# A change to a kernel

A Trainium2 kernel in raw Bass. Each change is traced through the code before it is run; then its result is given, and at the end why.

## The inputs

The reference program's inputs, by name, type and shape:

~~~text
x: float32 [4, 512, 512]
ctx_512: float32 [4, 512, 128]
L0_xattn_W0: float32 [8, 128, 64]
L0_xattn_a_self0: float32 [8, 64]
L0_xattn_a_neigh0: float32 [8, 64]
L0_xattn_b0: float32 [8, 64]
L0_xattn_W1: float32 [8, 512, 64]
L0_xattn_a_self1: float32 [8, 64]
L0_xattn_a_neigh1: float32 [8, 64]
L0_xattn_b1: float32 [8, 64]
L0_ffn_gate_w: float32 [16, 512]
L0_ffn_expert_up_w: float32 [16, 704, 512]
L0_ffn_expert_down_w: float32 [16, 512, 352]
L0_ffn_shared_up_w: float32 [1408, 512]
L0_ffn_shared_down_w: float32 [512, 704]
~~~

## The kernel

This version passes the check below. Parts that the changes do not touch are left out, as marked.

~~~python
import concourse.bass as bass
from concourse import mybir
from contextlib import ExitStack
def gat_then_experts(nc, x, ctxT, W0, as0, an0, b0, W1, as1, an1, b1, gateT, experts, out):
    f32 = mybir.dt.float32
    ALU = mybir.AluOpType
    ACT = mybir.ActivationFunctionType
    AX = mybir.AxisListType
    i32 = mybir.dt.int32
    f32r = mybir.dt.float32r
    G, N, D = x.shape
    P = 128
    NC = N // P
    H, F_IN, O = W0.shape
    KC = D // P
    TT = G * NC
    R = H * NC
    SLOPE = 0.2
    MASK = 1e10
    EPS = 1e-5
    HP = H // 2
    FEAT = O + 1
    AHEAD_T = 2
    RING = 5
    RING_T = 3
    UNITS = ((0, 0), (1, 0), (0, 1), (2, 0), (1, 1), (3, 0), (2, 1), (3, 1))
    NU = len(UNITS)
    TILES = NU * R
    TAIL = 24
    STEPS = (6, 10)
    EARLY, LAST = (0, 1, 2), 3
    T = G * N
    E = gateT.shape[1]
    NGR, TOPG, TOPK = 4, 2, 4
    EG = E // NGR
    U = experts.shape[0]
    SH = U - E
    DC = 3
    WL = experts.shape[2]
    I = (WL - DC * D) // (2 * KC)
    LASTD = I - (DC - 1) * P
    SS = SH * TT
    RS = T * TOPK // P + E - 1
    ALWAYS = T * TOPK // P
    PAIRS = (RS + 1) // 2
    GATHERS = 4
    AHEAD_G = 5
    RT = 2 * PAIRS + AHEAD_G
    TURNS_FREE = 4
    PADS = P
    UP = KC * 2 * I
    PIECES = ((0, UP // 2), (UP // 2, UP), (UP, WL))
    PARTS = len(PIECES)
    x_v = x.rearrange("g (c p) d -> p (g c) d", p=P)
    ctx = ExitStack()
    with ctx:
        def sb(name, shape, dt=f32):
            return ctx.enter_context(nc.sbuf_tensor(name, shape, dt))
        def pb(name, shape, dt=f32):
            return ctx.enter_context(nc.psum_tensor(name, shape, dt))
        def sem(name):
            return ctx.enter_context(nc.semaphore(name))
# ... lines 63 to 65 left out
        with nc.sbuf_tensor("attention", [P, 4 * WL], f32) as attention:
            pass
        split = ctx.enter_context(nc.sbuf_tensor("split", [P, 4 * WL], f32r))
        with nc.sbuf_tensor("w_stage", [P, 2 * WL], f32) as w_stage:
# ... lines 70 to 72 left out
        def shared_space(cols):
            at[0] += cols
            return attention[:, at[0] - cols:at[0]]
        w1_sb = shared_space(KC * H * O).rearrange("p (k h o) -> p k h o", k=KC, h=H)
        mask_b = shared_space(NC * N).rearrange("p (c n) -> p c n", c=NC)
# ... lines 78 to 83 left out
        with nc.sbuf_tensor("att_bc", [P, 4, H * O], f32) as att_bc:
# ... lines 85 to 94 left out
        FH = NC * H * FEAT
        def with_ones(ap):
            return ap.rearrange("p (c h o) -> p c h o", c=NC, h=H)
        mask_a = shared_space(NC * N).rearrange("p (c n) -> p c n", c=NC)
        feat_odd = with_ones(shared_space(FH))
# ... lines 100 to 112 left out
        t_rows = nc.dram_tensor("t_rows", [2, H, N], f32, kind="Internal").ap()
        with nc.sbuf_tensor("tri", [P, P], f32) as tri:
            pass
        tri_r = sb("tri_r", [P, P], f32r)
        with nc.sbuf_tensor("ones", [P, P], f32) as ones:
# ... lines 118 to 126 left out
        with nc.sbuf_tensor("feat_even", [P, FH], f32) as feat_even:
            pass
        feats = (with_ones(feat_even[:]), feat_odd)
        values = [a[:].rearrange("p (c m) -> p c m", c=NC) for a in (pos, prod)]
        below_zero = neg[:].rearrange("p (c m) -> p c m", c=NC)
# ... lines 132 to 151 left out
        with nc.sbuf_tensor("sq", [P, E, E], f32) as sq:
# ... lines 153 to 166 left out
        ENTRY = H * O // 2
        def entry_part(i, a):
            return entry[:, i, :, a * RT:(a + 1) * RT]
        idx_f = sb("idx_f", [P, RT])
        idx_tab = sb("idx_tab", [P, RT], i32)
# ... lines 172 to 181 left out
        sidx = sb("sidx", [P, 2], i32)
        sg = sb("sg", [P, I])
        hid = sb("hid", [P, I])
        hidT_hi = sb("hidT_hi", [P, DC, P], f32r)
        hidT_lo = sb("hidT_lo", [P, DC, P], f32r)
        up_sb = pos[:, 0:I]
        hidT = neg[:, 0:DC * P].rearrange("p (c q) -> p c q", q=P)
        y_sb = t_sb
        slot_x = [xg[:, 0, :], xg[:, 1, :], x_sb[:, 0, :], x_sb[:, 1, :]]
        zrow = sb("zrow", [PADS, D // 4])
        xn_rows = nc.dram_tensor("xn_rows", [T + PADS, D], f32, kind="Internal").ap()
        def tile_T(t):
            return x_sb[:, t, :].rearrange("p (k q) -> p k q", k=KC)
        def graph_rows(rows, g):
            return rows[g * N:(g + 1) * N, :].rearrange("(c p) d -> p c d", p=P)
        LATE_AT, SOFTMAX_AT, COUNTS_AT, ENTERS_AT = 3, 8, 14, 19
        GATHER_AT = (28, 28, 29, 30)
        LAST_GATES = SS - 3
        tr_ps = pb("tr_ps", [P, 2, NC, P])
        o_ps = pb("o_ps", [P, 2, N])
        f_ps = pb("f_ps", [P, NC, H * O])
        z_ps = f_ps[:, 0:2, :]
        t_ps = f_ps[:, 2, :]
        prep_ps = f_ps[:, 3, :]
        def mix_ps(h):
            return o_ps[:, h % 2, 0:NC * FEAT].rearrange("p (c o) -> p c o", c=NC)
        NORM_IN = {4: (0,), 7: (1, 2)}
        first_step, end_step = [0] * (NU + 1), [0] * (NU + 1)
        norm_step = {}
        for u in range(NU + 1):
            first_step[u] = end_step[u - 1] if u else 0
            for g in NORM_IN.get(u - 1, ()):
                norm_step[g] = first_step[u]
                first_step[u] += NC
            end_step[u] = first_step[u] + (STEPS[UNITS[u][1]] if u < NU else 0)
        unit_of = {gl: u for u, gl in enumerate(UNITS)}
        NORM_TURN_AT = ((1, 3, 5, 7), (1, 3, 5, 7), (25, 27, 29, 31))
        UNIT_ORDER = [(0, 0), (1, 0), (0, 1), (1, 1)] + [(t, v) for t in range(2, TT) for v in range(SH)]
        LOGITS_AT = [tuple(range(2 * s, 2 * s + 2)) for s in range(NC)] + [(2 * NC + c, 3 * NC + c) for c in range(NC)]
        SPLIT_HIGH_AT, SPLIT_LOW_AT = 8, 16
        SHARED_X_AT = (23, 25)
        SPLIT_COLS = [(p, c, min(c + N, b)) for p, (a, b) in enumerate(PIECES) for c in range(a, b, N)]
        TERMS_AT, TURN_AT, TURNED_AT, TURNED_LOW = 12, 13, (1, 3, 5, 7), 6
        FEATURES_AT = ((16, 19, 22, 25), (17, 21, 25, 29))
        EVAC_LAG, BIAS_LAG = 2, 5
        def down_bank(t):
            return f_ps[:, 1 if t == 1 else 2, :]
        def up_bank(n, part):
            if n < SS and n % 2 == 0:
                return tr_ps[:, part, :, :].rearrange("p c q -> p (c q)")[:, 0:I]
            return o_ps[:, part, 0:I]
        def hidden_ps(a, b):
            return f_ps[:, 0, a * P:b * P].rearrange("p (c q) -> p c q", q=P)
        w0_in = sem("w0_in")
        a1_in = sem("a1_in")
# ... lines 237 to 257 left out
        prep_done = sem("prep_done")
        prep_copied = sem("prep_copied")
        bias_added = sem("bias_added")
        slope_ready = sem("slope_ready")
# ... lines 262 to 275 left out
        MC = 7
# ... lines 277 to 315 left out
        def _(sp):
            def load_graph(g):
                sp.dma_start(x_sb[:, NC * g:NC * (g + 1), :], x_v[:, NC * g:NC * (g + 1), :]).then_inc(x_in[g], 16)
# ... lines 319 to 325 left out
            def load_shared(u):
                for p, (a, b) in enumerate(PIECES):
                    if u:
                        sp.wait_ge(raw_in[p], 16 * u)
                    sp.dma_start(w_stage[:, u * WL + a:u * WL + b], experts[E + u, :, a:b]).then_inc(raw_in[p], 16)
            def load_context(g):
                sp.wait_ge(prep_done, end_step[unit_of[g - 1, 0]])
                sp.dma_start(ctx_sb[:], ctxT[g, :, :]).then_inc(ctx_in, 16)
            def rows_out(u):
                sp.wait_ge(prep_copied, first_step[u] + (1 if UNITS[u][1] == 0 else KC + 1))
                sp.dma_start(t_rows[u % 2], st_sb[H:2 * H, :]).then_inc(t_out, 16)
                sp.wait_ge(t_out, 16 * u + 16)
            def row_in(u, h):
                q = H * u + h
                if q >= 2:
                    sp.wait_ge(z_ready, NC * (q - 1))
                sp.dma_start(t_sb[:, q % 2, :], t_rows[u % 2, h, :].partition_broadcast(P)).then_inc(t_in[q % 2], 16)
            def store_sum(g):
                sp.wait_ge(x2_ready, HP * (g + 1))
                sp.dma_start(graph_rows(out, g), x_sb[:, NC * g:NC * (g + 1), :]).then_inc(x2_out[g], 16)
            def store_normal(g):
                sp.wait_ge(xn_ready, NC * (g + 1))
                sp.dma_start(graph_rows(xn_rows, g), x_sb[:, NC * g:NC * (g + 1), :]).then_inc(xn_out[g], 16)
# ... lines 349 to 358 left out
            for u in range(NU):
                for h in range(2 if u == 0 else 0, H):
                    row_in(u, h)
                    if u == 0 and h in (2, 3):
# ... lines 363 to 385 left out
            def load_expert(e, i, n):
                for p, (a, b) in enumerate(PIECES):
                    sp.wait_ge(raw_in[p], 16 * n)
                    sp.sem_inc(sp_waited, 1)
                    sp.wait_ge(lo_ready, PARTS * (n - 2) + p + 1)
                    sp.dma_start(w_stage[:, i * WL + a:i * WL + b],
                                 experts[bass.ds(e, 1), :, a:b].rearrange("a p w -> p (a w)")).then_inc(raw_in[p], 16)
# ... lines 393 to 399 left out
        def _(pool):
            nc.gpsimd.memset(ident[:], 0.0).then_inc(setup_pool, 1)
            pool.wait_ge(setup_pool, 1)
            nc.gpsimd.affine_select(out=ident[:], in_=ident[:], compare_op=ALU.not_equal, fill=1.0,
                                    base=0, pattern=[[-1, P]], channel_multiplier=1).then_inc(consts, 1)
            for ap in feats:
                nc.gpsimd.memset(ap[:, :, :, O:FEAT], 1.0).then_inc(ones_set, 1)
            nc.gpsimd.memset(ones[:], 1.0).then_inc(moe_set, 1)
# ... lines 408 to 420 left out
            def from_max(r):
                pool.wait_ge(e_ready, r + 1)
                nc.gpsimd.tensor_scalar(ring[:, r % RING, :], ring[:, r % RING, :], -1.0, mx[:, r % RING:r % RING + 1],
                                        ALU.mult, ALU.add).then_inc(shifted, 1)
            def w1_product(i):
                if i == 0:
                    pool.wait_ge(a1_in, 32)
                    pool.wait_ge(w1_in, 16 * KC)
                k, n = i // 2, i % 2
                nc.gpsimd.tensor_tensor(w1_products[:, n, k, :], w1_sb[:, k, :, :].rearrange("p h o -> p (h o)"), att_bc[:, 2 + n, :],
                                        ALU.mult).then_inc(products_ready, 1)
            W1_LOW_AT = (17, 19, 21, 23)
            def w1_low_part(k):
                pool.wait_ge(w1_high, k + 1)
                nc.gpsimd.tensor_tensor(w1_lo[:, k, :], w1_sb[:, k, :, :].rearrange("p h o -> p (h o)"), w1_hi[:, k, :].bitcast(f32),
                                        ALU.subtract).then_inc(w1_low, 1)
            def add_residual(p):
                g, l = UNITS[p // HP]
                if l == 0:
                    return
                j = p % HP
                pool.wait_ge(elu_done, p + 1)
                xt = x_sb[:, NC * g:NC * (g + 1), j * P:(j + 1) * P]
                nc.gpsimd.tensor_tensor(xt, xt, values[p % 2], ALU.add).then_inc(x2_ready, 1)
            def add_bias(u, c):
                n = end_step[u] - NC + c
                pool.wait_ge(prep_copied, n + 1)
                if u == 0 and c == 0:
                    pool.wait_ge(b_in, 32)
                biased = feats[u % 2][:, c, :, 0:O]
                nc.gpsimd.tensor_tensor(biased, biased, att_bc[:, UNITS[u][1], :].rearrange("p (h o) -> p h o", h=H), ALU.add).then_inc(bias_added, 1)
            def mask_normalize(g, c):
                t = NC * g + c
                nc.gpsimd.tensor_scalar(masks[g][:, c, :], x_sb[:, t, :], minus_mean[:, t:t + 1],
                                        rstd[:, t:t + 1], ALU.add, ALU.mult).then_inc(mask_step, 1)
            def mask_scale(g, c):
                pool.wait_ge(mask_step, 2 * NC * g + (1, 2, 3, 5)[c])
                nc.gpsimd.tensor_scalar(masks[g][:, c, :], masks[g][:, c, :], -1.0, -MASK, ALU.add, ALU.mult).then_inc(mask_step, 1)
            def make_mask(g, i):
                if i == 0 and g == 1:
                    pool.wait_ge(inverse_ready, 1)
                if i == 0 and g == 2:
                    pool.wait_ge(wa1_ready, 2 * KC)
                    pool.wait_ge(inverse_ready, 2)
                if i == 0 and g == 3:
                    pool.wait_ge(e_ready, R * (unit_of[0, 1] + 1))
                if i < NC:
                    mask_normalize(g, i)
                if i >= 2:
                    mask_scale(g, i - 2)
            def first_split_low(n):
                p, a, b = SPLIT_COLS[n]
                pool.wait_ge(first_high, n + 1)
                low = nc.gpsimd.tensor_tensor(split[:, WL + a:WL + b], w_stage[:, a:b], split[:, a:b].bitcast(f32), ALU.subtract)
                if b == PIECES[p][1]:
                    low.then_inc(lo_ready, 1)
            def shared_x_low(t, i):
                pool.wait_ge(xT_ready, t + 1)
                nc.gpsimd.tensor_tensor(xT_lo[:, i, :, :], tile_T(t), xT_hi[:, i, :, :].bitcast(f32), ALU.subtract).then_inc(xT_split, 1)
            for c in range(NC):
                add_bias(0, c)
            for r in range(TILES + TAIL):
                if r < TILES:
                    from_max(r)
                u, at = (r - BIAS_LAG) // R + 1, (r - BIAS_LAG) % R
                if 1 <= u < NU and at in FEATURES_AT[UNITS[u][1]]:
                    add_bias(u, FEATURES_AT[UNITS[u][1]].index(at))
                for g, a in ((1, 22), (2, 2 * R), (3, 3 * R + 8)):
                    if 0 <= r - a < NC + 2:
                        make_mask(g, r - a)
                if 8 <= r < 8 + 2 * KC:
                    w1_product(r - 8)
                if r in W1_LOW_AT:
                    w1_low_part(W1_LOW_AT.index(r))
                if r % 8 == 3 and 0 <= (r - 19) // 8 < TILES // 8:
                    add_residual((r - 19) // 8)
                n = (r - R * (NU - 1) - SPLIT_LOW_AT) // 2
                if r % 2 == 0 and 0 <= n < len(SPLIT_COLS):
                    first_split_low(n)
                if r in (TILES, TILES + 1):
                    shared_x_low(r - TILES, r - TILES)
            def shared_gate(s):
                pool.wait_ge(silu_done, s + 1)
                if s >= 1:
                    pool.wait_ge(hid_turned, s)
                nc.gpsimd.tensor_tensor(hid[:], sg[:], up_sb, ALU.mult).then_inc(hid_ready, 1)
            def shared_hidden_low(s):
                pool.wait_ge(hidT_ready, s + 1)
                nc.gpsimd.tensor_tensor(hidT_lo[:, 0:DC - 1, :], hidT[:, 0:DC - 1, :], hidT_hi[:, 0:DC - 1, :].bitcast(f32), ALU.subtract)
                nc.gpsimd.tensor_tensor(hidT_lo[0:LASTD, DC - 1, :], hidT[0:LASTD, DC - 1, :],
                                        hidT_hi[0:LASTD, DC - 1, :].bitcast(f32), ALU.subtract).then_inc(hidT_split, 1)
            def add_rows(t, i):
                if t == 0:
                    for g in range(G):
                        pool.wait_ge(x2_out[g], 16)
                if t < TT - 1:
                    pool.wait_ge(sum_copied, t + 1)
                else:
                    pool.wait_ge(y_ready, 1)
                nc.gpsimd.dma_start(out[t * P:(t + 1) * P, :], y_sb[:, i, :], accum_op=ALU.add).then_inc(tile_out[i], 16)
            def shared_step(s):
                if s < LAST_GATES:
                    shared_gate(s)
                if 1 <= s < LAST_GATES:
                    shared_hidden_low(s - 1)
                t = s // 2
                if s % 2 == 0 and 1 <= t < TT - 1:
                    shared_x_low(t + 1, (t + 1) % 2)
                if s % 2 == 0 and t >= 2:
                    add_rows(t - 2, t % 2)
            def gather(r, b, copies, turns):
                pool.wait_ge(turned, turns + TURNS_FREE)
                nc.gpsimd.tensor_copy(gidx[:, b:b + 1], idx_tab[:, bass.ds(r, 1)]).then_inc(idx_copied, 1)
                pool.wait_ge(idx_copied, copies)
                pool.sem_inc(pool_waited, 1)
                nc.gpsimd.indirect_dma_start(slot_x[b], None, xn_rows, bass.IndirectOffsetOnAxis(ap=gidx[:, b:b + 1], axis=0),
                                             bounds_check=T + PADS - 1, oob_is_err=True).then_inc(xg_in[b], 16)
            def scatter(r, i, copies, first=False):
                nc.gpsimd.tensor_copy(sidx[:, i:i + 1], idx_tab[:, bass.ds(r, 1)]).then_inc(idx_copied, 1)
                if not first:
                    pool.wait_ge(added, 16 * r)
                pool.wait_ge(idx_copied, copies)
                pool.wait_ge(y_ready, r + 2)
                pool.sem_inc(pool_waited, 1)
                nc.gpsimd.indirect_dma_start(out, bass.IndirectOffsetOnAxis(ap=sidx[:, i:i + 1], axis=0), y_sb[:, i, :], None,
                                             bounds_check=T + PADS - 1, oob_is_err=True, compute_op=ALU.add).then_inc(added, 16)
# ... lines 547 to 561 left out
            def slot(q, j, first=False):
                r = 4 * q + j
                gather(r + AHEAD_G, (j + AHEAD_G) % GATHERS, 2 * r + 6, r + 2)
                scatter(r, j % 2, 2 * r + 7, first=first and j == 0)
# ... lines 566 to 586 left out
        def _(act):
            def first_deviation():
                act.wait_ge(var_done, 1)
                nc.scalar.activation(rstd[:, 0:NC], rstd[:, 0:NC], ACT.Sqrt).then_inc(std_done, 1)
            def slope_row(q):
                act.wait_ge(t_in[q % 2], 16 * (q // 2 + 1))
                if q >= 1:
                    act.wait_ge(z_ready, NC * q)
                nc.scalar.activation(t_ps, t_sb[:, q % 2, :], ACT.Copy, scale=SLOPE).then_inc(slope_ready, 1)
            def exp_step(r):
                act.wait_ge(T_done, r + 1)
                if r >= RING_T:
                    act.wait_ge(mixed, r - RING_T + 1)
                nc.scalar.activation(eT[:, r % RING_T, :, :], tr_ps[:, r % 2, :, :], ACT.Exp).then_inc(exp_ready, 1)
            def copy_terms(u):
                n = first_step[u] + (0 if UNITS[u][1] == 0 else KC)
                act.wait_ge(prep_done, n + 1)
                if u >= 1:
                    act.wait_ge(t_out, 16 * u)
                nc.scalar.activation(st_sb[:], prep_ps[0:2 * H, :], ACT.Copy).then_inc(prep_copied, 1)
            def copy_columns(u):
                n = first_step[u] + (1 if UNITS[u][1] == 0 else KC + 1)
                act.wait_ge(prep_done, n + 1)
                if u >= 2:
                    act.wait_ge(z_ready, R * (u - 1))
                turned_terms = prep_ps[:, 0:NC * 2 * H].rearrange("p (c h) -> p c h", c=NC)
                nc.scalar.activation(scol[:, u % 2, :, :], turned_terms[:, :, 0:H], ACT.Copy, scale=SLOPE - 1.0).then_inc(prep_copied, 1)
            def copy_turned_h(u, k):
                n = first_step[u] + k
                act.wait_ge(prep_done, n + 1)
                nc.scalar.activation(hT_hi[:, k, :], prep_ps, ACT.Copy).then_inc(turned_high, 1)
            def w1_high_part(k):
                act.wait_ge(w1_in, 16 * KC)
                nc.scalar.activation(w1_hi[:, k, :], w1_sb[:, k, :, :].rearrange("p h o -> p (h o)"), ACT.Copy).then_inc(w1_high, 1)
            def copy_features(u, c):
                n = end_step[u] - NC + c
                act.wait_ge(prep_done, n + 1)
                if u >= 2:
                    act.wait_ge(mixed, R * (u - 1))
                nc.scalar.activation(feats[u % 2][:, c, :, 0:O], prep_ps.rearrange("p (h o) -> p h o", h=H), ACT.Copy).then_inc(prep_copied, 1)
            def copy_normal(g, at):
                n = norm_step[g]
                if at in NORM_TURN_AT[g]:
                    c = NORM_TURN_AT[g].index(at)
                    act.wait_ge(prep_done, n + c + 1)
                    act.wait_ge(xn_out[g], 16)
                    nc.scalar.activation(tile_T(NC * g + c), prep_ps.rearrange("p (k q) -> p k q", k=KC), ACT.Copy).then_inc(prep_copied, 1)
            def first_split(at):
                n = (at - SPLIT_HIGH_AT) // 2
                if at % 2 or not 0 <= n < len(SPLIT_COLS):
                    return
                p, a, b = SPLIT_COLS[n]
                if n == 0:
                    act.wait_ge(prep_done, end_step[NU - 1])
                act.wait_ge(raw_in[p], 16)
                nc.scalar.activation(split[:, a:b], w_stage[:, a:b], ACT.Copy).then_inc(first_high, 1)
            def second_split(p):
                a, b = PIECES[p]
                if p == 0:
                    act.wait_ge(mixed, TILES)
                act.wait_ge(raw_in[p], 32)
                nc.scalar.activation(split[:, 2 * WL + a:2 * WL + b], w_stage[:, WL + a:WL + b], ACT.Copy).then_inc(hi_ready, 1)
            def shared_x(t, i):
                nc.scalar.activation(xT_hi[:, i, :, :], tile_T(t), ACT.Copy).then_inc(xT_ready, 1)
            def prepare(u, at):
                l = UNITS[u][1]
                if l == 1 and at in TURNED_AT:
                    copy_turned_h(u, TURNED_AT.index(at))
                if at == TERMS_AT:
                    copy_terms(u)
                if at == TURN_AT:
                    copy_columns(u)
                if at in FEATURES_AT[l]:
                    copy_features(u, FEATURES_AT[l].index(at))
            def value_step(q):
                p, i = q // 2, q % 2
                act.wait_ge(rec_ready, q + 1)
                if p >= 2 and i == 0:
                    act.wait_ge(elu_done, p - 1)
                    if UNITS[(p - 2) // HP][1] == 1:
                        act.wait_ge(x2_ready, HP * UNITS[(p - 2) // HP][0] + (p - 2) % HP + 1)
                for c in range(NC):
                    last = nc.scalar.activation(values[p % 2][:, c, O * i:O * i + O], mix_ps(q)[:, c, 0:O], ACT.Copy, scale=rec[:, q % 2, c:c + 1])
                last.then_inc(value_ready, 1)
            def elu_exp_step(p):
                if p >= 1:
                    act.wait_ge(elu_done, p)
                act.wait_ge(value_ready, 2 * p + 2)
                nc.scalar.activation(neg[:], (pos, prod)[p % 2][:], ACT.Relu, scale=-1.0).then_inc(min_ready, 1)
                act.wait_ge(min_ready, p + 1)
                nc.scalar.activation(neg[:], neg[:], ACT.Exp, scale=-1.0).then_inc(elu_exp, 1)
            copy_terms(0)
            copy_columns(0)
            first_deviation()
            copy_features(0, 0)
            slope_row(0)
            copy_features(0, 1)
            copy_features(0, 2)
            copy_features(0, 3)
            for r in range(TILES + TAIL):
                if r < TILES:
                    exp_step(r)
                if r == 0:
                    slope_row(1)
                u, at = (r - EVAC_LAG) // R + 1, (r - EVAC_LAG) % R
                if r in (10, 12, 14, 16):
                    w1_high_part((r - 10) // 2)
                if 1 <= u < NU:
                    prepare(u, at)
                for g in NORM_IN.get(u - 1, ()):
                    copy_normal(g, at)
                if r % NC == 3 and (r + 5) // NC < TILES // NC:
                    slope_row((r + 5) // NC)
                if r == TILES + NC - 1:
                    second_split(0)
                if r % NC == 3 and 0 <= (r - 7) // NC < TILES // NC:
                    value_step((r - 7) // NC)
                if r % 8 == 4 and 0 <= (r - 12) // 8 < TILES // 8:
                    elu_exp_step((r - 12) // 8)
                if r >= R * (NU - 1):
                    first_split(r - R * (NU - 1))
# ... lines 708 to 713 left out
            def split_high(i, p, unit):
                a, b = PIECES[p]
                act.wait_ge(raw_in[p], 16 * (unit + 1))
                nc.scalar.activation(split[:, bass.ds(i * 2 * WL + a, b - a)], w_stage[:, bass.ds(i * WL + a, b - a)], ACT.Copy).then_inc(hi_ready, 1)
            def silu(s):
                act.wait_ge(up_done, s + 1)
                nc.scalar.activation(sg[:], o_ps[:, 0, 0:I], ACT.Silu).then_inc(silu_done, 1)
            def x_high(n, i):
                act.wait_ge(turned, n + 1 - TT + TURNS_FREE)
                nc.scalar.activation(xT_hi[:, i, :, :], tr_ps[:, i, :, :], ACT.Copy).then_inc(xT_ready, 1)
            def hidden_high(s):
                act.wait_ge(hid_turned, s + 1)
                nc.scalar.activation(hidT_hi[:, 0:DC - 1, :], hidden_ps(0, DC - 1), ACT.Copy)
                nc.scalar.activation(hidT_hi[0:LASTD, DC - 1, :], f_ps[0:LASTD, 0, (DC - 1) * P:DC * P], ACT.Copy).then_inc(hidT_ready, 1)
            def shared_silu(s):
                act.wait_ge(up_done, s + 1)
                if s >= 1:
                    act.wait_ge(hid_ready, s)
                last = nc.scalar.activation(sg[:], up_bank(s, 0), ACT.Silu)
                if s < LAST_GATES:
                    last = nc.scalar.activation(up_sb, up_bank(s, 1), ACT.Copy)
                last.then_inc(silu_done, 1)
            def shared_hidden(s):
                act.wait_ge(hid_turned, s + 1)
                for out_, in_ in ((hidT, hidden_ps), (hidT_hi, hidden_ps)):
                    nc.scalar.activation(out_[:, 0:DC - 1, :], in_(0, DC - 1), ACT.Copy)
                    last = nc.scalar.activation(out_[0:LASTD, DC - 1, :], in_(DC - 1, DC)[0:LASTD].rearrange("p c q -> p (c q)"), ACT.Copy)
                last.then_inc(hidT_ready, 1)
            def shared_sum(t):
                act.wait_ge(down_done, UNIT_ORDER.index((t, 1)) + 1)
                if t >= 2:
                    act.wait_ge(tile_out[t % 2], 16 * (t // 2))
                nc.scalar.activation(y_sb[:, t % 2, :], down_bank(t), ACT.Copy).then_inc(sum_copied, 1)
            def copy_late(n):
                act.wait_ge(late_turned, n + 1)
                act.wait_ge(xn_out[LAST], 16)
                nc.scalar.activation(tile_T(LAST * NC + n), f_ps[:, 0, :].rearrange("p (k q) -> p k q", k=KC), ACT.Copy).then_inc(late_copied, 1)
            second_split(1)
            act.wait_ge(x2_ready, G * HP - 1)
# ... lines 753 to 807 left out
        def _(dve):
            made = [0]
            def then(ins):
                made[0] += 1
                ins.then_inc(setup_dve, 1)
                dve.wait_ge(setup_dve, made[0])
# ... lines 814 to 819 left out
            def statistics(t):
                dve.wait_ge(x_in[t // NC], 16)
                return nc.vector.bn_stats(stats[:, t, :], x_sb[:, t, :])
            def deviation(a, b):
                for t in range(a, b):
                    last = nc.vector.bn_aggr(mv[:, t, :], stats[:, t, :])
                then(last)
                nc.vector.tensor_scalar(minus_mean[:, a:b], mv[:, a:b, 0], -1.0, None, ALU.mult)
                nc.vector.tensor_scalar(rstd[:, a:b], mv[:, a:b, 1], EPS, None, ALU.add).then_inc(var_done, 1)
            def inverse_deviation(a, b, count):
                dve.wait_ge(std_done, count)
                return nc.vector.reciprocal(rstd[:, a:b], rstd[:, a:b])
            def mask_normalize(g, c):
                t = NC * g + c
                nc.vector.tensor_scalar(masks[g][:, c, :], x_sb[:, t, :], mv[:, t, 0:1],
                                        rstd[:, t:t + 1], ALU.subtract, ALU.mult).then_inc(mask_step, 1)
            def mask_scale(g, c):
                dve.wait_ge(mask_step, 2 * NC * g + (1, 2, 3, 5)[c])
                nc.vector.tensor_scalar(masks[g][:, c, :], masks[g][:, c, :], -1.0, -MASK, ALU.add, ALU.mult).then_inc(mask_step, 1)
            def make_mask(g, i):
                if i < NC:
                    mask_normalize(g, i)
                if i >= 2:
                    mask_scale(g, i - 2)
            def slope_step(r):
                u, h, c, q = r // R, r // NC % H, r % NC, r // NC
                if r % R == 0:
                    dve.wait_ge(prep_copied, first_step[u] + (2 if UNITS[u][1] == 0 else KC + 2))
                if c == 0:
                    dve.wait_ge(slope_ready, q + 1)
                if r >= 2:
                    dve.wait_ge(e_ready, r - 1)
                nc.vector.scalar_tensor_tensor(z_ps[:, r % 2, :], t_ps, scol[:, u % 2, c, h:h + 1], t_sb[:, q % 2, :],
                                               ALU.add, ALU.min).then_inc(z_ready, 1)
            def score_step(r):
                u, c, slot = r // R, r % NC, r % RING
                if r % R == 0:
                    dve.wait_ge(mask_step, 2 * NC * (UNITS[u][0] + 1))
                dve.wait_ge(z_ready, r + 1)
                if r >= RING:
                    dve.wait_ge(T_done, r - RING + 1)
                nc.vector.tensor_tensor_reduce(
                    out=ring[:, slot, :], in0=z_ps[:, r % 2, :], in1=masks[UNITS[u][0]][:, c, :],
                    scale=1.0, scalar=3.0e38, op0=ALU.add, op1=ALU.min,
                    accum_out=mx[:, slot:slot + 1]).then_inc(e_ready, 1)
            def reciprocal_step(q):
                dve.wait_ge(mixed, NC * q + NC)
                if q >= 2:
                    dve.wait_ge(value_ready, q - 1)
                nc.vector.reciprocal(rec[:, q % 2, :], mix_ps(q)[:, :, O]).then_inc(rec_ready, 1)
            def elu_step(p):
                u, j = p // HP, p % HP
                g, l = UNITS[u]
                dve.wait_ge(elu_exp, p + 1)
                if l == 0:
                    if g >= 1:
                        dve.wait_ge(prep_done, first_step[unit_of[g - 1, 1]] + j + 1)
                    out_ = h_sb[:, :, j * P:(j + 1) * P]
                else:
                    out_ = values[p % 2]
                nc.vector.scalar_tensor_tensor(out_, below_zero, -1.0, values[p % 2], ALU.add, ALU.max).then_inc(elu_done, 1)
            def sum_product(i):
                k, n = i // 2, i % 2
                dve.wait_ge(products_ready, i + 1)
                nc.vector.tensor_reduce(out=wa[:, 1 + k, n * H:(n + 1) * H], in_=w1_products[:, n, k, :].rearrange("p (h o) -> p h o", h=H),
                                        op=ALU.add, axis=AX.X, negate=True).then_inc(wa1_ready, 1)
            def turned_low(u, k):
                i = [v for v in range(u) if UNITS[v][1] == 1]
                dve.wait_ge(turned_high, KC * len(i) + k + 1)
                if u == unit_of[0, 1] and k == 0:
                    dve.wait_ge(products_ready, 2 * KC)
                    dve.wait_ge(w1_low, KC)
                nc.vector.tensor_tensor(hT_lo[:, k, :], prep_ps, hT_hi[:, k, :].bitcast(f32), ALU.subtract).then_inc(prep_copied, 1)
            def normal_statistics(g, c):
                if c == 0:
                    dve.wait_ge(x2_ready, HP * (g + 1))
                last = nc.vector.bn_stats(stats[:, NC * g + c, :], x_sb[:, NC * g + c, :])
                if c == NC - 1:
                    then(last)
            def newton_first(a, b):
                for t in range(a, b):
                    last = nc.vector.bn_aggr(mv[:, t, :], stats[:, t, :])
                then(last)
                v, y, bits = newton[:, 0, a:b], rstd[:, a:b], newton[:, 1, a:b].bitcast(i32)
                then(nc.vector.tensor_scalar(v, mv[:, a:b, 1], EPS, None, ALU.add))
                then(nc.vector.tensor_scalar(bits, v.bitcast(i32), 1, None, ALU.logical_shift_right))
                then(nc.vector.tensor_scalar(y.bitcast(i32), bits, -1.0, float(0x5f3759df), ALU.mult, ALU.add))
            def newton_round(a, b):
                v, y, w = newton[:, 0, a:b], rstd[:, a:b], newton[:, 1, a:b]
                then(nc.vector.scalar_tensor_tensor(w, y, -0.5, y, ALU.mult, ALU.mult))
                then(nc.vector.tensor_tensor(w, w, v, ALU.mult))
                then(nc.vector.scalar_tensor_tensor(y, w, 1.5, y, ALU.add, ALU.mult))
            def later_deviation(n):
                a, b = 2 * NC, TT
                if n == 0:
                    newton_first(a, b)
                    then(nc.vector.tensor_scalar(minus_mean[:, a:b], mv[:, a:b, 0], -1.0, None, ALU.mult))
                else:
                    newton_round(a, b)
                if n == 3:
                    dve.sem_inc(inverse_ready, 1)
            def normalize(g, c):
                t = NC * g + c
                if c == 0:
                    dve.wait_ge(x2_out[g], 16)
                nc.vector.tensor_scalar(x_sb[:, t, :], x_sb[:, t, :], mv[:, t, 0:1], rstd[:, t:t + 1],
                                        ALU.subtract, ALU.mult).then_inc(xn_ready, 1)
            def normal_step(g, n):
                if 0 <= n < NC:
                    normal_statistics(g, n)
                if n == NC:
                    newton_first(NC * g, NC * (g + 1))
                if NC < n <= NC + 3:
                    newton_round(NC * g, NC * (g + 1))
                if NORM_WRITE <= n < NORM_WRITE + NC:
                    normalize(g, n - NORM_WRITE)
            NORM_FROM, NORM_WRITE = 14, 9
# ... lines 937 to 978 left out
            def step(ins):
                steps[0] += 1
                ins.then_inc(route_step, 1)
                return steps[0]
            def after(n):
                dve.wait_ge(route_step, n)
            def wide(ap, n):
                return ap.unsqueeze(len(ap.shape)).to_broadcast(list(ap.shape) + [n])
            def second_low(p):
                a, b = PIECES[p]
                if p == 0:
                    dve.wait_ge(lo_ready, PARTS)
                dve.wait_ge(hi_ready, p + 1)
                nc.vector.tensor_tensor(split[:, 3 * WL + a:3 * WL + b], w_stage[:, WL + a:WL + b],
                                        split[:, 2 * WL + a:2 * WL + b].bitcast(f32), ALU.subtract).then_inc(lo_ready, 1)
# ... lines 994 to 1013 left out
            def ranks(out_, in_, scratch, n):
                last = step(nc.vector.memset(out_, 0.0))
                for f in range(n):
                    step(nc.vector.tensor_tensor(scratch[:, :, 0:f + 1], wide(in_[:, :, f], f + 1), in_[:, :, 0:f + 1], ALU.is_gt))
                    if f + 1 < n:
                        step(nc.vector.tensor_tensor(scratch[:, :, f + 1:n], wide(in_[:, :, f], n - f - 1), in_[:, :, f + 1:n], ALU.is_ge))
                    after(steps[0])
                    last = step(nc.vector.tensor_tensor(out_, out_, scratch, ALU.add))
                    after(last)
# ... lines 1023 to 1117 left out
            def split_low(i, p, count_before):
                a, b = PIECES[p]
                dve.wait_ge(hi_ready, count_before - PARTS + p + 1)
                nc.vector.tensor_tensor(split[:, bass.ds((i * 2 + 1) * WL + a, b - a)], w_stage[:, bass.ds(i * WL + a, b - a)],
                                        split[:, bass.ds(i * 2 * WL + a, b - a)].bitcast(f32), ALU.subtract).then_inc(lo_ready, 1)
            def gate(r):
                dve.wait_ge(silu_done, SS + r + 1)
                nc.vector.tensor_tensor(hid[:], sg[:], o_ps[:, 1, 0:I], ALU.mult).then_inc(hid_ready, 1)
            def x_low(r, i):
                dve.wait_ge(xT_ready, TT + r + 1)
                nc.vector.tensor_tensor(xT_lo[:, i, :, :], tr_ps[:, i, :, :], xT_hi[:, i, :, :].bitcast(f32), ALU.subtract).then_inc(xT_split, 1)
            def hidden_low(r):
                dve.wait_ge(hidT_ready, SS + r + 1)
                nc.vector.tensor_tensor(hidT_lo[:, 0:DC - 1, :], hidden_ps(0, DC - 1), hidT_hi[:, 0:DC - 1, :].bitcast(f32), ALU.subtract)
                nc.vector.tensor_tensor(hidT_lo[0:LASTD, DC - 1, :], f_ps[0:LASTD, 0, (DC - 1) * P:DC * P],
                                        hidT_hi[0:LASTD, DC - 1, :].bitcast(f32), ALU.subtract).then_inc(hidT_split, 1)
            def weigh(r, i, first=False):
                dve.wait_ge(down_done, SS + r + 1)
                if first:
                    dve.wait_ge(tile_out[i], 16 * (TT // 2))
                else:
                    dve.wait_ge(added, 16 * r - 16)
                nc.vector.tensor_scalar(y_sb[:, i, :], f_ps[:, 2, :], w_tab[:, bass.ds(r, 1)], None, ALU.mult).then_inc(y_ready, 1)
            def shared_add_last():
                dve.wait_ge(down_done, SS)
                dve.wait_ge(tile_out[1], 16 * (TT // 2 - 1))
                nc.vector.tensor_copy(y_sb[:, 1, :], f_ps[:, 2, :]).then_inc(y_ready, 1)
            def slot(r, i, first=False):
                def weigh_before():
                    if first and r == 0:
                        shared_add_last()
                    else:
                        weigh(r - 1, 1 - i, first=first)
                new = dve.value_load(ctl[0:1, 2, bass.ds(r, 1)], min_val=0, max_val=E - 1)
# ... lines 1152 to 1166 left out
            def last_gate(s):
                dve.wait_ge(silu_done, s + 1)
                dve.wait_ge(hid_turned, s)
                nc.vector.tensor_tensor(hid[:], sg[:], up_bank(s, 1), ALU.mult).then_inc(hid_ready, 1)
            def last_hidden_low(s):
                dve.wait_ge(hidT_ready, s + 1)
                if s == LAST_GATES - 1:
                    dve.wait_ge(hidT_split, s)
                nc.vector.tensor_tensor(hidT_lo[:, 0:DC - 1, :], hidT[:, 0:DC - 1, :], hidT_hi[:, 0:DC - 1, :].bitcast(f32), ALU.subtract)
                nc.vector.tensor_tensor(hidT_lo[0:LASTD, DC - 1, :], hidT[0:LASTD, DC - 1, :],
                                        hidT_hi[0:LASTD, DC - 1, :].bitcast(f32), ALU.subtract).then_inc(hidT_split, 1)
# ... lines 1178 to 1205 left out
        def _(pe):
            pe.wait_ge(consts, 1)
            pe.wait_ge(wa_ready, 1)
            def transpose_step(r):
                pe.wait_ge(shifted, r + 1)
                if r >= 2:
                    pe.wait_ge(exp_ready, r - 1)
                for m in range(NC):
                    last = nc.tensor.transpose(tr_ps[:, r % 2, m, :], ring[:, r % RING, m * P:(m + 1) * P], ident[:])
                last.then_inc(T_done, 1)
            def mix_step(r):
# ... lines 1217 to 1225 left out
                for m in range(NC):
                    last = nc.tensor.matmul(mix_ps(q)[:, c, :], eT[:, r % RING_T, m, :], feats[u % 2][:, m, h, :],
                                            start=(m == 0), stop=(m == NC - 1))
                last.then_inc(mixed, 1)
            def rows(w, k):
                return w[:, k, :, :].rearrange("p h o -> p (h o)")
            def bank_free(n):
                if n >= 1:
                    pe.wait_ge(prep_copied, n)
            def turn_h(u, k):
                n = first_step[u] + k
                pe.wait_ge(elu_done, HP * unit_of[UNITS[u][0], 0] + k + 1)
                bank_free(n)
                for c in range(NC):
                    last = nc.tensor.transpose(prep_ps[:, c * P:(c + 1) * P], h_sb[:, c, k * P:(k + 1) * P], ident[:])
                last.then_inc(prep_done, 1)
            def terms(u, k):
                g, l = UNITS[u]
                n = first_step[u] + (0 if l == 0 else KC)
                if k == 0:
                    if l == 0:
                        pe.wait_ge(ctx_in, 16 * g + 16)
                    else:
                        pe.wait_ge(wa1_split, 1)
                    bank_free(n)
                bank = prep_ps[0:2 * H, :]
                if l == 0:
                    nc.tensor.matmul(bank, wa[:, 0, :], ctx_sb[:], start=True, stop=True).then_inc(prep_done, 1)
                else:
                    nc.tensor.matmul(bank, wa_hi[:, k, :], hT_hi[:, k, :], start=(k == 0), stop=False)
                    nc.tensor.matmul(bank, wa_lo[:, k, :], hT_hi[:, k, :], start=False, stop=False)
                    done = nc.tensor.matmul(bank, wa_hi[:, k, :], hT_lo[:, k, :], start=False, stop=(k == KC - 1))
                    if k == KC - 1:
                        done.then_inc(prep_done, 1)
            def turn_terms(u):
                n = first_step[u] + (1 if UNITS[u][1] == 0 else KC + 1)
                pe.wait_ge(prep_copied, n)
                for c in range(NC):
                    last = nc.tensor.transpose(prep_ps[:, c * 2 * H:(c + 1) * 2 * H], st_sb[:, c * P:(c + 1) * P], ident[0:2 * H, 0:2 * H])
                last.then_inc(prep_done, 1)
            def features(u, c, k):
                l = UNITS[u][1]
                n = end_step[u] - NC + c
                if k == 0:
                    bank_free(n)
                bank = prep_ps
                if l == 0:
                    nc.tensor.matmul(bank, ctx_sb[:, c * P:(c + 1) * P], rows(w0_sb, 0), start=True, stop=True).then_inc(prep_done, 1)
                else:
                    if c == 0 and k == 0:
                        pe.wait_ge(w1_low, KC)
                    high, low = hT_hi[:, k, c * P:(c + 1) * P], hT_lo[:, k, c * P:(c + 1) * P]
                    nc.tensor.matmul(bank, high, w1_hi[:, k, :], start=(k == 0), stop=False)
                    nc.tensor.matmul(bank, high, w1_lo[:, k, :], start=False, stop=False)
                    done = nc.tensor.matmul(bank, low, w1_hi[:, k, :], start=False, stop=(k == KC - 1))
                    if k == KC - 1:
                        done.then_inc(prep_done, 1)
            def normal(g, at):
                n = norm_step[g]
                if at in NORM_TURN_AT[g]:
                    c = NORM_TURN_AT[g].index(at)
                    t = NC * g + c
                    pe.wait_ge(xn_ready, t + 1)
                    bank_free(n + c)
                    for k in range(KC):
                        last = nc.tensor.transpose(prep_ps[:, k * P:(k + 1) * P], x_sb[:, t, k * P:(k + 1) * P], ident[:])
                    last.then_inc(prep_done, 1)
            def prepare(u, at):
                l = UNITS[u][1]
                if l == 0:
                    if at == TERMS_AT:
                        terms(u, 0)
                    if at in FEATURES_AT[0]:
                        features(u, FEATURES_AT[0].index(at), 0)
                else:
                    if at in TURNED_AT:
                        turn_h(u, TURNED_AT.index(at))
# ... lines 1303 to 1323 left out
            def late_turn(s):
                n = s - LATE_AT
                t = LAST * NC + n
                pe.wait_ge(xn_ready, t + 1)
                pe.wait_ge(hidT_ready, s - 1)
                for k in range(KC):
                    last = nc.tensor.transpose(f_ps[:, 0, k * P:(k + 1) * P], x_sb[:, t, k * P:(k + 1) * P], ident[:])
                last.then_inc(late_turned, 1)
            def logits(t):
                if t == 0:
                    pe.wait_ge(gate_in, 16)
                    pe.wait_ge(prep_copied, first_step[NU])
                if t >= LAST * NC:
                    pe.wait_ge(late_copied, t - LAST * NC + 1)
                for k in range(KC):
                    last = nc.tensor.matmul(f_ps[:, 3, t * E:(t + 1) * E], tile_T(t)[:, k, :], gate_sb[:, k, :],
                                            start=(k == 0), stop=(k == KC - 1))
                if t == TT - 1:
                    last.then_inc(late_logits, 1)
            def counts():
                pe.wait_ge(moe_consts, MC)
                pe.wait_ge(sel_ready, 1)
                chosen_all = chosen[:].rearrange("p t e -> p (t e)")
                nc.tensor.matmul(f_ps[:, 3, 0:TT * E], tri_r[:], chosen_all, start=True, stop=True)
                last = nc.tensor.matmul(f_ps[:, 1, 0:TT * E], ones_r[:], chosen_all, start=True, stop=True)
                last.then_inc(counted, 1)
            def enter(t, i, first=False, last=False):
                pe.wait_ge(entry_ready, t + 1)
                for k in range(TOPK):
                    done = nc.tensor.matmul(f_ps[:, 1, 0:ENTRY], row_hot[:, i, k, :], entry[:, i, k, :],
                                            start=(first and k == 0), stop=(last and k == TOPK - 1))
                done.then_inc(entered, 1)
            def turn(n, i, arrived, count, b=None):
                pe.wait_ge(arrived, count)
                rows_in = slot_x[i if b is None else b]
                for k in range(KC):
                    last = nc.tensor.transpose(tr_ps[:, i, k, :], rows_in[:, k * P:(k + 1) * P], ident[:])
                last.then_inc(turned, 1)
            def up(n, i, s, half):
# ... lines 1363 to 1365 left out
                for part in range(2):
                    for k in range(KC):
                        at = half * 2 * WL + (2 * k + part) * I
                        hi, lo = split[:, bass.ds(at, I)], split[:, bass.ds(at + WL, I)]
                        bank = up_bank(s if isinstance(s, int) else SS, part)
                        nc.tensor.matmul(bank, xT_hi[:, i, k, :], hi, start=(k == 0), stop=False)
                        nc.tensor.matmul(bank, xT_hi[:, i, k, :], lo, start=False, stop=False)
                        last = nc.tensor.matmul(bank, xT_lo[:, i, k, :], hi, start=False, stop=(k == KC - 1))
                last.then_inc(up_done, 1)
            def down(s, half, free, first=True, final=True, load=lambda: None, bank=f_ps[:, 2, :]):
                pe.wait_ge(hidT_split, s + 1)
                if free is not None:
                    pe.wait_ge(y_ready, free)
                for c in range(DC):
                    rows = P if c < DC - 1 else LASTD
                    at = half * 2 * WL + UP + c * D
                    if c == DC - 1:
                        loaded = load()
                    hi, lo = split[0:rows, bass.ds(at, D)], split[0:rows, bass.ds(at + WL, D)]
                    nc.tensor.matmul(bank, hidT_hi[0:rows, c, :], hi, start=(first and c == 0), stop=False)
                    nc.tensor.matmul(bank, hidT_hi[0:rows, c, :], lo, start=False, stop=False)
                    last = nc.tensor.matmul(bank, hidT_lo[0:rows, c, :], hi, start=False, stop=(final and c == DC - 1))
                last.then_inc(down_done, 1)
                return loaded
            def turn_hidden(s):
                pe.wait_ge(hid_ready, s + 1)
                if isinstance(s, int) and LATE_AT <= s + 1 < LATE_AT + NC:
                    pe.wait_ge(late_copied, s + 2 - LATE_AT)
                for c in range(DC):
                    rows = P if c < DC - 1 else LASTD
                    last = nc.tensor.transpose(f_ps[0:rows, 0, c * P:(c + 1) * P], hid[:, c * P:c * P + rows], ident[:])
                last.then_inc(hid_turned, 1)
            def shared_up(s):
                t, v = UNIT_ORDER[s]
                up(t, t % 2, s, v)
            def shared_down(s, **load):
                t, v = UNIT_ORDER[s]
                if v == 0 and t >= 2:
                    pe.wait_ge(sum_copied, 1 if t == 2 else t)
                return down(s, v, None, first=(v == 0), final=(v == 1), bank=down_bank(t), **load)
            def between(s):
                if s < len(LOGITS_AT):
                    for t in LOGITS_AT[s]:
                        logits(t)
                if LATE_AT <= s < LATE_AT + NC:
                    late_turn(s)
                if s == COUNTS_AT:
                    counts()
                n = 2 * (s - ENTERS_AT)
                if 0 <= n < TT:
                    enter(n, 0, n == 0, False)
                    enter(n + 1, 1, False, n + 1 == TT - 1)
# ... lines 1418 to 1432 left out
            def expert_of(r):
                return pe.value_load(ctl[0:1, 0, bass.ds(r, 1)], min_val=0, max_val=E - 1)
            def routed_up(r, i, expert):
                pe.wait_ge(lo_ready, PARTS * (SH + expert) + PARTS - 1)
                up(TT + r, i, SS + r, expert % 2)
            def routed_down(r, expert, load=lambda: None):
                pe.wait_ge(lo_ready, PARTS * (SH + expert) + PARTS)
                return down(SS + r, expert % 2, 1 + r, load=load)
# ... lines 1441 to 1451 left out
            def slot(q, j):
                r, n, i = 4 * q + j, j + 3, j % 2
                expert = pe.snap(carried[i], min_val=0, max_val=E - 1)
                later = routed_down(r, expert, load=lambda: expert_of(r + 2))
                turn_hidden(SS + r + 1)
                routed_up(r + 2, i, later)
                pe.reg_mov(carried[i], later)
                turn(TT + r + 3, 1 - i, xg_in[n % GATHERS], 16 * (q + n // GATHERS + 1), n % GATHERS)
# ... lines 1460 to 1476 left out
_IN = ("x", "ctxT", "W0", "as0", "an0", "b0", "W1", "as1", "an1", "b1", "gateT", "experts")
def kernel(**inputs):
# ... lines 1479 to 1483 left out
    P, D, I, E = 128, 512, 352, 16
    def up_rows(w):
        return w.T.reshape(D // P, P, 2 * I).transpose(1, 0, 2).reshape(P, -1)
    def down_rows(w):
        full = np.zeros((3 * P, D), w.dtype)
        full[:I] = w.T
        return full.reshape(3, P, D).transpose(1, 0, 2).reshape(P, -1)
    units = [(a["expert_up_w"][e], a["expert_down_w"][e]) for e in range(E)]
    S = 2 * I
# ... lines 1493 to 1501 left out
    args = [nc.dram_tensor(f"in_{n}", v.shape, mybir.dt.from_np(v.dtype), kind="ExternalInput").ap() for n, v in arrays.items()]
    T = a["x"].shape[0] * a["x"].shape[1]
    out = nc.dram_tensor("out_rows", (T + P, D), mybir.dt.float32, kind="ExternalOutput").ap()
# ... lines 1505 to 1508 left out
~~~

## The check

Each version is built for the chip and then run in the instruction-level simulator with its race detector on. The run must end, and the outputs must be finite and agree with the reference within bounds. A version can fail by a data race, a semaphore race, a deadlock, NaN or inf, wrong values, a read of memory that it has not written, or a refusal by the build. The simulator fills memory that was never written with NaN and refuses most reads of bytes that still belong to an earlier tile.

## Change 1, to the kernel above

~~~diff
--- before.py
+++ after.py
@@ -203,6 +203,8 @@
         z_ps = f_ps[:, 0:2, :]
         t_ps = f_ps[:, 2, :]
         prep_ps = f_ps[:, 3, :]
+        def features_ps(u, c):
+            return prep_ps if u or c % 2 == 0 else o_ps[:, 1, :]
         def mix_ps(h):
             return o_ps[:, h % 2, 0:NC * FEAT].rearrange("p (c o) -> p c o", c=NC)
         NORM_IN = {4: (0,), 7: (1, 2)}
@@ -477,9 +479,9 @@
             def shared_x_low(t, i):
                 pool.wait_ge(xT_ready, t + 1)
                 nc.gpsimd.tensor_tensor(xT_lo[:, i, :, :], tile_T(t), xT_hi[:, i, :, :].bitcast(f32), ALU.subtract).then_inc(xT_split, 1)
-            for c in range(NC):
-                add_bias(0, c)
             for r in range(TILES + TAIL):
+                if r < NC:
+                    add_bias(0, r)
                 if r < TILES:
                     from_max(r)
                 u, at = (r - BIAS_LAG) // R + 1, (r - BIAS_LAG) % R
@@ -623,7 +625,7 @@
                 act.wait_ge(prep_done, n + 1)
                 if u >= 2:
                     act.wait_ge(mixed, R * (u - 1))
-                nc.scalar.activation(feats[u % 2][:, c, :, 0:O], prep_ps.rearrange("p (h o) -> p h o", h=H), ACT.Copy).then_inc(prep_copied, 1)
+                nc.scalar.activation(feats[u % 2][:, c, :, 0:O], features_ps(u, c).rearrange("p (h o) -> p h o", h=H), ACT.Copy).then_inc(prep_copied, 1)
             def copy_normal(g, at):
                 n = norm_step[g]
                 if at in NORM_TURN_AT[g]:
@@ -679,8 +681,8 @@
             copy_columns(0)
             first_deviation()
             copy_features(0, 0)
+            copy_features(0, 1)
             slope_row(0)
-            copy_features(0, 1)
             copy_features(0, 2)
             copy_features(0, 3)
             for r in range(TILES + TAIL):
@@ -1267,8 +1269,8 @@
                 l = UNITS[u][1]
                 n = end_step[u] - NC + c
                 if k == 0:
-                    bank_free(n)
-                bank = prep_ps
+                    bank_free(n if u or c == 0 else n - 1)
+                bank = features_ps(u, c)
                 if l == 0:
                     nc.tensor.matmul(bank, ctx_sb[:, c * P:(c + 1) * P], rows(w0_sb, 0), start=True, stop=True).then_inc(prep_done, 1)
                 else:
~~~

### Trace

1. Hunks in order.
 - New helper `features_ps(u, c)`: `prep_ps` (bank 3 of `f_ps`), or `o_ps[:, 1, :]` for u = 0 and odd c.
 - Pool: the four `add_bias(0, c)` move from before the loop to loop trips r = 0..3, each ahead of `from_max(r)`; semaphores `bias_added`, `shifted`.
 - ACT: `copy_features` reads the helper's bank; increments `prep_copied`.
 - ACT prologue: `copy_features(0, 1)` now precedes `slope_row(0)`.
 - PE: unit 0's features wait on `n - 1` for c ≥ 1, and write the helper's bank.

2. Shapes. `prep_ps` is viewed as NC blocks of P columns and KC blocks of P, and `o_ps` is `[P, 2, N]`. With D = 512, KC = 4; with NC = 4, N = 512. `f_ps` is `[P, NC, H * O]`, with banks of 512 fp32. `o_ps[:, 1, :]` is one full 2 KiB bank, so the "p (h o)" view with H·O = 512 fits it, and the matmul stays in one bank. ACT may read PSUM. The operands are legal.

3. PE counts for unit 0: `first_step[0]` = 0, `end_step[0]` = 6, so n = 2 + c. Terms and turned terms raise `prep_done` to 1 and 2, features to 3, 4, 5, 6. `prep_copied` becomes 1, 2 after `copy_terms` and `copy_columns`, then 3..6.
 - c = 0 waits 2 and writes `prep_ps`, whose turned terms are already read.
 - c = 1 waits 2 and writes `o_ps` bank 1.
 - c = 2 waits 3, hence copy 0 is out of `prep_ps`.
 - c = 3 waits 4, hence copy 1 is out of `o_ps` bank 1.
 Is any bank overwritten before its copy? Each wait names the copy two back, which is the last reader of that bank.

4. Can ACT read early or collide with PE? `copy_features` still waits `prep_done` ≥ n + 1 = 3, 4, 5, 6. Matmuls complete in program order by the Trainium skill's TensorE page, so the value 4 means feature 1 is written. While ACT reads one bank, PE can write only the other. Copy 3 may still read `o_ps` bank 1 when the first mix of head 0 writes `o_ps` bank 0: different banks.

5. Who next writes `o_ps` bank 1? `mix_ps(1)`, first at r = 4. It reads `eT`, produced by `exp_step`, which ACT issues after `copy_features(0, 3)`. The ScalarE queue is strict FIFO in the skill's PSUM page. The mix also needs all four biased features; `add_bias(0, 3)` waits `prep_copied` ≥ 6, the count raised by that copy. mix_step's own waits are partly left out, and so is the early setup's use of PSUM; the printed lines show no earlier user of `o_ps`.

6. Does unit 1 still find `prep_ps` free? Its first step has n = 6 and `bank_free(6)` waits `prep_copied` ≥ 6, all four copies. For u ≥ 1 `n if u or c == 0` leaves the old wait and `features_ps` returns `prep_ps`. `load_context(1)` waits `prep_done` ≥ 6, so all five reads of `ctx_sb` in unit 0 are over.

7. Moving the ACT copy: could `copy_features(0, 1)` wait for something only `slope_row(0)` enables? It needs `prep_done` 4, from a matmul waiting only on `prep_copied` 2 and its operands. In the old Pool order all four bias adds preceded `from_max(0)`, so features had to precede any `transpose_step(0)` on PE. No cycle appears. `slope_row(0)` writes `f_ps` bank 2, untouched by either feature bank.

8. Pool order: bias 0, max 0, bias 1, max 1, bias 2, max 2, bias 3, max 3. `from_max(2)` needs `e_ready` 3. Scores 0..2 need `z_ready`, `prep_copied` 2, `slope_ready` 1 and the first mask; only r ≥ 5 waits on `T_done`. Does mix 0 block anything needed for bias 3? With `AHEAD_T = 2`, PE reaches mix 0 after transposes up to 2, needing `shifted` 3 and `exp_ready` 1 for r = 2. All are available without a mix; `exp_step` first waits on `mixed` at r = 3. Bias 3 then runs before `from_max(3)`.

9. Does anything use `shifted` as cover for biased features? `bias_added` still counts 1..4 for unit 0 in the same order, and later calls continue from 5. Whether mix_step waits for 4 at its start lies in omitted lines; a dedicated counter incremented in every unit gives no sign otherwise. The wait on `b_in` stays with c = 0, before every bias.

10. Are the semaphores unambiguous? In this window `prep_copied` rises only on ACT and `prep_done` only on PE; DVE's `turned_low` increments belong to layer-1 units, after 6. `bias_added` rises only on Pool. No wait has competing increments.

11. The riskiest new access is the feature pair in `o_ps` bank 1 against the first head-1 mix; ACT's order before `exp_step` and `add_bias(0, 3)` on `prep_copied` 6 close it. The remaining exposure is mix_step's unseen wait on `bias_added`. The forecast is a pass.

Verdict before the run: it passes the check (chance of passing: 86 in 100).

### Result

The version passed the check. It also gave the right result on a Trainium2 chip.

## Why change 1 passed

A near version failed with a data race:

~~~text
PsumBankConflict: PSUM bank conflict (core 0): Activation READ(f_ps) and the earlier PE WRITE(f_ps) both use PSUM bank 7, partitions 0-31, and nothing orders them: the earlier instruction is PE instruction #6 and engine Activation is only synchronized with PE instructions through #5.
Prior Instruction I-8052 :  PE Matmult wait:S[prep_copied]>=1 out=[dt.float32@f_ps_set+1536:[[2048, 128], [1, 512]]] in=[dt.float32@w0_sb_set:[[512, 128], [1, 512]], dt.float32@ctx_sb_set:[[512, 128], [1, 128]]] start_tensor_calc=True stop_tensor_calc=True tile_size=(128, 128) tile_position=(0, 0)  update:S[prep_done]++1
[cut]
~~~

From that version to this one:

~~~diff
--- before.py
+++ after.py
@@ -1270,5 +1270,5 @@
                 n = end_step[u] - NC + c
                 if k == 0:
-                    bank_free(n if u else n - 1)
+                    bank_free(n if u or c == 0 else n - 1)
                 bank = features_ps(u, c)
                 if l == 0:
~~~

The easiest place to break is feature 0 of unit 0. The two-bank scheme lets PE run one copy ahead, but `features_ps(0, 0)` is `prep_ps`, where the turned terms lie until `copy_columns(0)` reads them. With n = 2, `bank_free(n if u or c == 0 else n - 1)` makes PE wait for `prep_copied` 2, the increment of that copy.

The near version's `bank_free(n if u else n - 1)` waits for 1, as the message prints: `wait:S[prep_copied]>=1`. By the printed code PE issues one terms matmul and four transposes, #1 to #5, so the named #6 is feature 0. `copy_columns(0)` waits for `prep_done` 2, which covers PE only through #5. The message does not print the ACT instruction, but it is likely this copy.

For c = 1, 2, 3 the waits are 2, 3, 4. Feature 1 uses free bank 1 of `o_ps`; features 2 and 3 follow copies 0 and 1 out of their banks. `copy_features` waits for `prep_done` 3 to 6.

The rule comes from the message and the Trainium skill's PSUM page: two engines on one bank and quadrant must be ordered. The code supplies that order.

The trace in hindsight. The forecast was right. Step 3 decided it: "c = 0 waits 2 and writes `prep_ps`, whose turned terms are already read", with waits 2, 2, 3, 4 recounted correctly. Two side remarks are wrong, without effect on the forecast. Step 3's "Each wait names the copy two back, which is the last reader of that bank" holds only for c = 2 and 3: the wait of c = 0 names the copy just before it, and the wait of c = 1 names a reader of `prep_ps`, not of `o_ps`. Step 4's "Copy 3 may still read `o_ps` bank 1" during the first head-0 mix contradicts step 5: that mix also reads `eT`, which ACT writes only after copy 3. Step 11 ranked the head-1 mix as the riskiest access, while the near version shows that the tightest wait was the one of c = 0. Steps 5, 8 and 9 leaned on the left-out `mix_step`: its `bias_added` wait and the issue order of PE. The pass shows no race or deadlock there on the schedule run, but the wait itself stays unprinted. The right result on the chip agrees with it.

To carry over. When one PSUM bank becomes an alternating pair and the free-bank wait is loosened by one, check the first use separately: the bank may still hold an earlier, different product whose reader needs the old count.
